# A change to a kernel

A Trainium2 kernel in raw Bass. Each change is traced through the code before it is run; then its result is given, and at the end why.

## The inputs

From the reference program:

~~~python
kernel_name = 'mk_rec_standalone_d1_rec_r8_07e430'
~~~

The reference program's inputs, by name, type and shape:

~~~text
r_dense_x: float32 [2048, 13]
r_sparse_idx: int32 [2048, 26, 4]
L0_rec_emb_tables: float32 [26, 12500, 64]
L0_rec_bot_W0: float32 [512, 13]
L0_rec_bot_b0: float32 [512]
L0_rec_bot_W1: float32 [256, 512]
L0_rec_bot_b1: float32 [256]
L0_rec_bot_W2: float32 [64, 256]
L0_rec_bot_b2: float32 [64]
L0_rec_top_W0: float32 [512, 415]
L0_rec_top_b0: float32 [512]
L0_rec_top_W1: float32 [256, 512]
L0_rec_top_b1: float32 [256]
L0_rec_top_W2: float32 [1, 256]
L0_rec_top_b2: float32 [1]
~~~

## The kernel

This version passes the check below. Lines that stand in the diff are not repeated here, as marked.

~~~python
from contextlib import ExitStack
# ... lines 2 to 52 stand in the diff
        def ps(name, shape):
# ... lines 54 to 533 stand in the diff
    import numpy as np
    import concourse.bacc as bacc
# ... lines 536 to 554 stand in the diff
        "bb0": np.asarray(L0_rec_bot_b0),
# ... lines 556 to 565 stand in the diff
        "tb2": np.asarray(L0_rec_top_b2),
    }
    arrays = {f"in_{name}": np.ascontiguousarray(a) for name, a in arrays.items()}
    nc = bacc.Bacc("TRN2", target_bir_lowering=False, num_devices=1)
    args = [nc.dram_tensor(name, a.shape, mybir.dt.from_np(a.dtype), kind="ExternalInput").ap() for name, a in arrays.items()]
    out = nc.dram_tensor("out_y", (samples, 1), F32, kind="ExternalOutput").ap()
    dlrm_kernel(nc, *args, out)
    return run_bass_kernel_spmd(nc, [arrays], core_ids=[0]).results[0]["out_y"]
~~~

## The check

Each version is built for the chip and then run in the instruction-level simulator with its race detector on. The run must end, and the outputs must be finite and agree with the reference within bounds. A version can fail by a data race, a semaphore race, a deadlock, NaN or inf, wrong values, a read of memory that it has not written, or a refusal by the build. The simulator fills memory that was never written with NaN and refuses most reads of bytes that still belong to an earlier tile. The race detector takes semaphore waits and drains, with what follows from them, as order. Queue order serves between TensorE's matmuls and transposes, except in the row-tile case below; on another engine it does not order a compute instruction's write after an earlier compute instruction's read, whatever the distance. It also counts as data races, when nothing orders them, two engines on one PSUM bank and 32-partition quadrant, reads included; two matmuls from different row tiles of one tiling mode into one bank and quadrant; and two Pool instructions in which different Q7 cores both read or both write the same 16 partitions, the cores being counted from each operand's start partition. A wait on an engine's compute instruction covers its earlier compute instructions. Most reads of SBUF or PSUM bytes last written under another tensor's name are refused, padding included.

## Change 1, to the kernel above

~~~diff
--- before.py
+++ after.py
@@ -2,51 +2,48 @@
 import concourse.bass as bass
 from concourse import mybir
 F32 = mybir.dt.float32
-BF16 = mybir.dt.bfloat16
 I32 = mybir.dt.int32
 ALU = mybir.AluOpType
 ACT = mybir.ActivationFunctionType
 AX = mybir.AxisListType
 P = 128
-Q = 32
-ACT_SAMPLES, DVE_SAMPLES = (0, 1), (2, 3)
-def dlrm_kernel(nc, dense, sparse_idx, emb, bw0, bb0, bw1, bb1, bw2, bb2, tw0x, tw0z, tb0, tw1, tb1, tw2, tb2, out):
-    dense_in, groups, lanes = dense.shape
-    samples, tables, lookups = sparse_idx.shape
+LANES = 128
+FEATURES = 512
+X_AT = 448
+ONE_AT = 447
+def feature_start(pair):
+    if pair == 12:
+        return 0
+    if pair == 11:
+        return 52
+    return 128 + sum(4 * (k + 1) for k in range(pair + 1, 11))
+def dlrm_kernel(nc, dense, sparse_idx, emb, bw0, bb0, bw1, bb1, bw2, bb2, tw0, tw1, tb1, tw2, tb2, out):
+    dense_in, samples = dense.shape
+    _, tables, lookups = sparse_idx.shape
     rows_per_table = emb.shape[1]
     dim = emb.shape[2]
-    assert lanes == P and groups * lanes == samples
     vectors = tables + 1
-    assert 2 * dim == P and vectors <= Q
+    pairs = tables // 2
+    assert pairs == 13 and tables == 2 * pairs and 2 * dim == P
+    assert X_AT + dim == FEATURES and feature_start(0) + 4 <= ONE_AT
     h1, h2 = bw0.shape[1], bw1.shape[2]
-    t1, t2 = tw0x.shape[1], tw1.shape[2]
+    t1, t2 = tw0.shape[2], tw1.shape[2]
     kb1, kb2, kt1, kt2 = h1 // P, h2 // P, t1 // P, t2 // P
     assert kb1 == kt1 == 4 and kb2 == kt2 == 2
-    column_sets = -(-vectors // 4)
-    all_sets = range(column_sets)
-    first_sets, last_sets = range(0, 4), range(4, column_sets)
-    fetched_tables = tables - 1
-    kept = tables - 1
-    pairs = -(-fetched_tables // 2)
-    assert fetched_tables == 2 * pairs - 1 and pairs == 13
-    quads = [range(0, 4), range(4, 8), range(8, 12), range(12, 13)]
-    ids_a, ids_b = 7, pairs - 7
-    turns = 8
-    fours = lanes // turns // 4
-    chunk_rows = 125
-    chunks = rows_per_table // chunk_rows
-    assert chunk_rows * chunks == rows_per_table
-    batch = 5
-    batches = chunks // batch
-    ring = 5
-    early = ring
-    assert batches == 4 * ring
-    pieces = 4
-    piece = chunks // pieces
+    chunks = FEATURES // P
+    groups = -(-samples // LANES)
+    count = [min(LANES, samples - g * LANES) for g in range(groups)]
+    full = samples // LANES
+    spans = [range(b, min(b + 4, groups - 1)) for b in range(0, groups - 1, 4)] + [range(groups - 1, groups)]
+    span_of = {g: b for b, span in enumerate(spans) for g in span}
+    def columns(span):
+        return slice(span[0] * LANES, span[0] * LANES + sum(count[g] for g in span))
+    def width(span):
+        return sum(count[g] for g in span)
+    widest = max(width(span) for span in spans)
+    per_sample = tables * lookups
     emb_rows = emb.rearrange("t r d -> (t r) d")
-    kept_rows = emb[kept].rearrange("(p c) d -> p c d", c=chunks)
-    idx_by_lane = sparse_idx.rearrange("(p g) t l -> p (g t l)", g=groups)
-    per_group = tables * lookups
+    idx_flat = sparse_idx.rearrange("b t l -> b (t l)")
     with ExitStack() as ctx:
         def sb(name, shape, dt=F32):
             return ctx.enter_context(nc.sbuf_tensor(name, shape, dt))
@@ -54,480 +51,291 @@
             return ctx.enter_context(nc.psum_tensor(name, shape, F32))
         def sem(name):
             return ctx.enter_context(nc.semaphore(name))
-        raw_idx = sb("raw_idx", [P, groups * per_group], I32)
-        row_ids = sb("row_ids", [P, tables, lookups], I32)
+        raw_idx = sb("raw_idx", [P, groups, per_sample], I32)
+        row_ids = sb("row_ids", [P, groups, tables, lookups], I32)
         base_int = sb("base_int", [P, tables, lookups], I32)
-        table_base = sb("table_base", [P, tables, lookups])
-        fetched = sb("fetched", [P, pairs, 2, lookups, dim])
-        sums = sb("sums", [P, pairs, 2, dim])
+        table_base = sb("table_base", [P, per_sample])
+        fetched = sb("fetched", [P, 2, tables, lookups, dim])
+        vec = sb("vec", [P, 2, FEATURES + tables * dim])
+        products = sb("products", [P, 2, 2 * tables * dim])
         identity = sb("identity", [P, P])
-        ones = sb("ones", [P, P])
-        zeros = sb("zeros", [P, P], BF16)
-        vec = sb("vec", [dim + 1, lanes, Q])
-        z = sb("z", [P, column_sets, lanes])
-        raw_piece = sb("raw_piece", [chunk_rows, 2, piece, dim])
-        high_mid = sb("high_mid", [chunk_rows, chunks, 2 * dim], BF16)
-        low = sb("low", [chunk_rows, chunks, dim], BF16)
-        row_int = sb("row_int", [chunk_rows, chunks], I32)
-        row_of = sb("row_of", [chunk_rows, chunks])
-        onehot = sb("onehot", [chunk_rows, ring * batch, lookups * lanes], BF16)
-        spread = sb("spread", [P, lookups, lanes])
-        mid_sums = sb("mid_sums", [dim, lookups, lanes])
-        part_sums = sb("part_sums", [dim, 3, lanes])
-        high_mid_sum = sb("high_mid_sum", [dim, lanes])
-        dense_sb = sb("dense_sb", [dense_in + 1, groups * lanes])
+        ones = sb("ones", [1, P])
+        dense_sb = sb("dense_sb", [dense_in + 1, samples])
         bw0_sb = sb("bw0_sb", [dense_in + 1, h1])
         bw1_sb = sb("bw1_sb", [P, kb1, h2])
         bb1_sb = sb("bb1_sb", [P, kb2])
         bw2_sb = sb("bw2_sb", [P, kb2, dim])
-        bb2_sb = sb("bb2_sb", [dim, 1])
-        bh1 = sb("bh1", [P, kb1, lanes])
-        bh2 = sb("bh2", [P, kb2, lanes])
-        tw0x_sb = sb("tw0x_sb", [dim + 1, t1])
-        tw0z_sb = sb("tw0z_sb", [P, column_sets, t1])
+        bb2_sb = sb("bb2_sb", [1, dim])
+        bh1 = sb("bh1", [P, kb1, widest])
+        bh2 = sb("bh2", [P, kb2, samples])
+        tw0_sb = sb("tw0_sb", [P, chunks, t1])
         tw1_sb = sb("tw1_sb", [P, kt1, t2])
         tb1_sb = sb("tb1_sb", [P, kt2])
         tw2_sb = sb("tw2_sb", [P, kt2, 1])
         tb2_sb = sb("tb2_sb", [1, 1])
-        th1 = sb("th1", [P, kt1, lanes])
-        th2 = sb("th2", [P, kt2, lanes])
-        y = sb("y", [1, lanes, groups])
-        pair_ps = ps("pair_ps", [P, 4, lanes])
-        z_ps = [ps(f"z_ps{i}", [P, fours, P]) for i in range(2)]
-        index_ps = ps("index_ps", [P, lookups, lanes])
-        high_mid_ps = ps("high_mid_ps", [P, lookups, lanes])
-        low_ps = ps("low_ps", [P, lookups, lanes])
-        first_ps = ps("first_ps", [P, kt1, lanes])
-        rest_ps = ps("rest_ps", [P, 4, lanes])
+        turned = sb("turned", [P, 2, chunks, widest])
+        th1 = sb("th1", [P, kt1, widest])
+        th2 = sb("th2", [P, kt2, widest])
+        y = sb("y", [1, samples])
+        first_ps = ps("first_ps", [P, 4, 512])
+        second_ps = ps("second_ps", [P, 2, 512])
+        turn_ps = ps("turn_ps", [P, chunks, P])
+        late_ps = ps("late_ps", [P, 512])
         idx_first = sem("idx_first")
         idx_rest = sem("idx_rest")
         bot_loaded = sem("bot_loaded")
         top_loaded = sem("top_loaded")
         base_made = sem("base_made")
-        rows_made = sem("rows_made")
         identity_made = sem("identity_made")
         consts_set = sem("consts_set")
+        pads_set = sem("pads_set")
         ids_ready = sem("ids_ready")
-        gathered = [sem(f"gathered{k}") for k in range(pairs)]
-        reduced = sem("reduced")
-        quad_done = sem("quad_done")
-        quad_copied = sem("quad_copied")
+        gathered = [[sem(f"gathered{s}_{k}") for k in range(pairs)] for s in range(2)]
+        summed = sem("summed")
+        multiplied = sem("multiplied")
+        zreduced = sem("zreduced")
         bot1_done = sem("bot1_done")
         bot1_relu = sem("bot1_relu")
         bot2_done = sem("bot2_done")
         bot2_relu = sem("bot2_relu")
         bot3_done = sem("bot3_done")
         x_ready = sem("x_ready")
-        z_done = sem("z_done")
-        z_copied_act = sem("z_copied_act")
-        z_copied_dve = sem("z_copied_dve")
+        transposed = sem("transposed")
+        turned_made = sem("turned_made")
         top1_done = sem("top1_done")
         top1_relu = sem("top1_relu")
         top2_done = sem("top2_done")
         top2_relu = sem("top2_relu")
         top3_done = sem("top3_done")
         y_ready = sem("y_ready")
-        piece_in = [sem(f"piece_in{i}") for i in range(2)]
-        high_made = sem("high_made")
-        rest_made = sem("rest_made")
-        mid_made = sem("mid_made")
-        low_made = sem("low_made")
-        spread_made = sem("spread_made")
-        index_done = sem("index_done")
-        onehot_made = sem("onehot_made")
-        onehot_used = sem("onehot_used")
-        mid_copied = sem("mid_copied")
-        parts_summed = sem("parts_summed")
-        high_mid_added = sem("high_mid_added")
-        kept_ready = sem("kept_ready")
         stored = sem("stored")
         block = ctx.enter_context(nc.Block())
-        def z_from(turn, r, q, sets):
-            columns = slice(r * Q + 4 * sets[0] + q, r * Q + 4 * sets[-1] + 4, 4)
-            return z_ps[turn % 2][r * Q:(r + 1) * Q, :, columns].rearrange("p n j -> p j n")
-        def z_to(turn, r, q, sets):
-            return z[q * Q:(q + 1) * Q, sets[0]:sets[-1] + 1, turn * 4 * fours + r:(turn + 1) * 4 * fours:4]
         @block.sync
         def _(sp):
-            sp.dma_start(raw_idx[:, 0:per_group], idx_by_lane[:, 0:per_group]).then_inc(idx_first, 16)
-            sp.dma_start(raw_idx[:, per_group:], idx_by_lane[:, per_group:]).then_inc(idx_rest, 16)
-            for n in range(pieces):
-                if n == 2:
-                    sp.dma_start(tw0x_sb[0:dim, :], tw0x).then_inc(top_loaded, 16)
-                    sp.dma_start(tw0x_sb[dim:dim + 1, :], tb0.rearrange("(a n) -> a n", a=1)).then_inc(top_loaded, 16)
-                    sp.dma_start(tw0z_sb[:, :, :], tw0z).then_inc(top_loaded, 16)
-                    sp.dma_start(tw1_sb[:, :, :], tw1).then_inc(top_loaded, 16)
-                    sp.dma_start(tb1_sb[:, :], tb1).then_inc(top_loaded, 16)
-                    sp.dma_start(tw2_sb[:, :, :], tw2).then_inc(top_loaded, 16)
-                    sp.dma_start(tb2_sb[:, :], tb2.rearrange("(a n) -> a n", a=1)).then_inc(top_loaded, 16)
-                if n >= 2:
-                    sp.wait_ge(low_made, n - 1)
-                sp.dma_start(raw_piece[:, n % 2, :, :], kept_rows[:, n * piece:(n + 1) * piece, :]).then_inc(piece_in[n % 2], 16)
-            sp.wait_ge(y_ready, groups)
-            sp.dma_start(out.rearrange("(a n) c -> a (n c)", a=1), y.rearrange("a p g -> a (p g)")).then_inc(stored, 16)
-            sp.wait_ge(stored, 16)
+            sp.dma_start(raw_idx[0:count[0], 0, :], idx_flat[0:LANES, :]).then_inc(idx_first, 16)
+            sp.dma_start(raw_idx[0:LANES, 1:full, :],
+                         idx_flat[LANES:full * LANES, :].rearrange("(g p) n -> p g n", p=LANES)).then_inc(idx_rest, 16)
+            if full < groups:
+                sp.dma_start(raw_idx[0:count[full], full, :], idx_flat[full * LANES:, :]).then_inc(idx_rest, 16)
+            sp.dma_start(tw0_sb[:, :, :], tw0).then_inc(top_loaded, 16)
+            sp.dma_start(tw1_sb[:, :, :], tw1).then_inc(top_loaded, 16)
+            sp.dma_start(tb1_sb[:, :], tb1).then_inc(top_loaded, 16)
+            sp.dma_start(tw2_sb[:, :, :], tw2).then_inc(top_loaded, 16)
+            sp.dma_start(tb2_sb[:, :], tb2.rearrange("(a n) -> a n", a=1)).then_inc(top_loaded, 16)
+            for b, span in enumerate(spans):
+                sp.wait_ge(y_ready, b + 1)
+                sp.dma_start(out[columns(span), :].rearrange("n a -> a n"), y[0:1, columns(span)]).then_inc(stored, 16)
+            sp.wait_ge(stored, 16 * len(spans))
         @block.gpsimd
         def _(pool):
             pool.iota(base_int[:, :, :], pattern=[[rows_per_table, tables], [0, lookups]], base=0,
                       channel_multiplier=0).then_inc(base_made, 1)
             pool.wait_ge(base_made, 1)
-            pool.tensor_copy(table_base[:, :, :], base_int[:, :, :]).then_inc(base_made, 1)
-            pool.iota(row_int[:, :], pattern=[[1, chunks]], base=0, channel_multiplier=chunks).then_inc(rows_made, 1)
-            pool.wait_ge(rows_made, 1)
-            pool.tensor_copy(row_of[:, :], row_int[:, :]).then_inc(rows_made, 1)
+            pool.tensor_copy(table_base[:, :], base_int[:, :, :].rearrange("p t l -> p (t l)")).then_inc(base_made, 1)
             pool.memset(identity[:, :], 0.0).then_inc(identity_made, 1)
             pool.wait_ge(identity_made, 1)
             pool.affine_select(out=identity[:, :], in_=identity[:, :], compare_op=ALU.not_equal, fill=1.0, base=0,
                                pattern=[[-1, P]], channel_multiplier=1).then_inc(identity_made, 1)
-            pool.wait_ge(rows_made, 2)
-            pool.wait_ge(identity_made, 2)
-            def gather(pair_range, end=fetched_tables):
-                for k in pair_range:
-                    for t in range(2 * k, min(2 * k + 2, end)):
+            pool.wait_ge(ids_ready, 1)
+            for g in range(groups):
+                if g == 1:
+                    pool.wait_ge(ids_ready, 2 if full == groups else 3)
+                for k in range(pairs):
+                    if g >= 2:
+                        pool.wait_ge(summed, pairs * (g - 2) + k + 1)
+                    for t in range(2 * k, 2 * k + 2):
                         for l in range(lookups):
                             pool.indirect_dma_start(
-                                out=fetched[:, k, t % 2, l, :], out_offset=None, in_=emb_rows,
-                                in_offset=bass.IndirectOffsetOnAxis(ap=row_ids[:, t, l:l + 1], axis=0),
-                            ).then_inc(gathered[k], 16)
-            pool.wait_ge(ids_ready, 1)
-            gather(range(0, ids_a))
-            pool.wait_ge(ids_ready, 2)
-            gather(range(ids_a, pairs), tables)
-            due_a = pool.alloc_register("due_a")
-            due_b = pool.alloc_register("due_b")
-            pool.reg_mov(due_a, 3)
-            with pool.Fori(1, groups):
-                pool.wait_ge(ids_ready, due_a)
-                pool.reg_add(due_b, due_a, 1)
-                gather(range(0, ids_a))
-                pool.wait_ge(ids_ready, due_b)
-                pool.reg_add(due_a, due_b, 1)
-                gather(range(ids_a, pairs))
+                                out=fetched[0:count[g], g % 2, t, l, :], out_offset=None, in_=emb_rows,
+                                in_offset=bass.IndirectOffsetOnAxis(ap=row_ids[0:count[g], g, t, l:l + 1], axis=0),
+                            ).then_inc(gathered[g % 2][k], 16)
         @block.scalar
         def _(act):
             act.dma_start(bw0_sb[1:dense_in + 1, :], bw0).then_inc(bot_loaded, 16)
             act.dma_start(bw0_sb[0:1, :], bb0.rearrange("(a n) -> a n", a=1)).then_inc(bot_loaded, 16)
-            act.dma_start(dense_sb[1:dense_in + 1, :], dense.rearrange("k g p -> k (g p)")).then_inc(bot_loaded, 16)
+            act.dma_start(dense_sb[1:dense_in + 1, :], dense).then_inc(bot_loaded, 16)
             act.dma_start(bw1_sb[:, :, :], bw1).then_inc(bot_loaded, 16)
             act.dma_start(bb1_sb[:, :], bb1).then_inc(bot_loaded, 16)
             act.dma_start(bw2_sb[:, :, :], bw2).then_inc(bot_loaded, 16)
-            act.dma_start(bb2_sb[:, :], bb2).then_inc(bot_loaded, 16)
-            for n in range(pieces):
-                part = slice(n * piece, (n + 1) * piece)
-                act.wait_ge(piece_in[n % 2], 16 * (n // 2 + 1))
-                act.activation(high_mid[:, part, 0:dim], raw_piece[:, n % 2, :, :], ACT.Copy).then_inc(high_made, 1)
-                act.wait_ge(rest_made, n + 1)
-                act.activation(high_mid[:, part, dim:2 * dim], raw_piece[:, n % 2, :, :], ACT.Copy).then_inc(mid_made, 1)
-            def copy_mid(g):
-                act.wait_ge(onehot_used, batches * g)
-                act.activation(mid_sums[:, :, :], high_mid_ps[dim:P, :, :], ACT.Copy).then_inc(mid_copied, 1)
-            def copy_quads(g, gathers, first_quad, end_quad):
-                for n in range(first_quad, end_quad):
-                    quad = quads[n]
-                    first, count = 2 * quad[0] + 1, len(quad)
-                    act.wait_ge(quad_done, len(quads) * g + (n + 1))
-                    last = act.activation(vec[0:dim, :, first:first + 2 * count:2].rearrange("p b k -> p k b"),
-                                          pair_ps[0:dim, 0:count, :], ACT.Copy)
-                    if 2 * quad[-1] + 1 < gathers:
-                        last = act.activation(vec[0:dim, :, first + 1:first + 2 * count:2].rearrange("p b k -> p k b"),
-                                              pair_ps[dim:P, 0:count, :], ACT.Copy)
-                    last.then_inc(quad_copied, 1)
-            def copy_z(begun, sets):
-                for turn in range(turns):
-                    act.wait_ge(z_done, begun + (turn + 1))
-                    for r in ACT_SAMPLES:
-                        for q in range(4):
-                            last = act.activation(z_to(turn, r, q, sets), z_from(turn, r, q, sets), ACT.Copy)
-                    last.then_inc(z_copied_act, 1)
-            def finish(g):
-                act.wait_ge(top3_done, g + 1)
-                act.activation(y[0:1, :, bass.ds(g, 1)].rearrange("a b g -> a (b g)"), rest_ps[0:1, 3, :],
-                               ACT.Sigmoid, bias=tb2_sb[0:1, 0:1]).then_inc(y_ready, 1)
-            def group(g, gathers):
-                copy_quads(g, gathers, 0, len(quads))
-                copy_mid(g + 1)
-                copy_z(turns * g, all_sets)
-                finish(g)
-            def last_group(g):
-                copy_quads(g, fetched_tables, 0, 2)
-                copy_z(turns * g, first_sets)
-                copy_quads(g, fetched_tables, 2, len(quads))
-                copy_z(turns * (g + 1), last_sets)
-                finish(g)
-            act.wait_ge(top_loaded, 16 * 7)
-            group(0, tables)
-            with act.Fori(1, groups - 1) as g:
-                group(g, fetched_tables)
-            last_group(groups - 1)
+            act.dma_start(bb2_sb[:, :], bb2.rearrange("(a n) -> a n", a=1)).then_inc(bot_loaded, 16)
+            def bottom(b):
+                n = width(spans[b])
+                act.wait_ge(bot1_done, b + 1)
+                act.activation(bh1[:, :, 0:n], first_ps[:, :, 0:n], ACT.Relu).then_inc(bot1_relu, 1)
+                act.wait_ge(bot2_done, b + 1)
+                for m in range(kb2):
+                    last = act.activation(bh2[:, m, columns(spans[b])], second_ps[:, m, 0:n], ACT.Relu,
+                                          bias=bb1_sb[:, m:m + 1])
+                last.then_inc(bot2_relu, 1)
+            def place_x(g):
+                act.wait_ge(bot3_done, g + 1)
+                if g >= 2:
+                    act.wait_ge(zreduced, pairs * (g - 1))
+                    act.wait_ge(transposed, 2 * (g - 1))
+                act.activation(vec[0:count[g], g % 2, X_AT:X_AT + dim], late_ps[0:count[g], 0:dim],
+                               ACT.Relu).then_inc(x_ready, 1)
+            def place_features(g):
+                b = span_of[g]
+                at = slice((g - spans[b][0]) * LANES, (g - spans[b][0]) * LANES + count[g])
+                act.wait_ge(transposed, 2 * g + 1)
+                if b >= 2:
+                    act.wait_ge(top1_done, b - 1)
+                act.activation(turned[:, b % 2, 1:chunks, at], turn_ps[:, 1:chunks, 0:count[g]],
+                               ACT.Copy).then_inc(turned_made, 1)
+                act.wait_ge(transposed, 2 * g + 2)
+                act.activation(turned[:, b % 2, 0, at], late_ps[:, dim:dim + count[g]], ACT.Copy).then_inc(turned_made, 1)
+            def top(b):
+                n = width(spans[b])
+                act.wait_ge(top1_done, b + 1)
+                act.activation(th1[:, :, 0:n], first_ps[:, :, 0:n], ACT.Relu).then_inc(top1_relu, 1)
+                act.wait_ge(top2_done, b + 1)
+                for m in range(kt2):
+                    last = act.activation(th2[:, m, 0:n], second_ps[:, m, 0:n], ACT.Relu, bias=tb1_sb[:, m:m + 1])
+                last.then_inc(top2_relu, 1)
+                act.wait_ge(top3_done, b + 1)
+                act.activation(y[0:1, columns(spans[b])], first_ps[0:1, 0, 0:n], ACT.Sigmoid,
+                               bias=tb2_sb[0:1, 0:1]).then_inc(y_ready, 1)
+            act.wait_ge(bot_loaded, 16 * 7)
+            bottom(0)
+            place_x(0)
+            place_x(1)
+            for b in range(1, len(spans)):
+                bottom(b)
+            act.wait_ge(top_loaded, 16 * 5)
+            for g in range(groups):
+                place_features(g)
+                if g + 2 < groups:
+                    place_x(g + 2)
+                if g == spans[span_of[g]][-1]:
+                    top(span_of[g])
         @block.vector
         def _(dve):
-            def make_ids(column, half, end=fetched_tables):
-                at = slice(0, 2 * ids_a) if half == 0 else slice(2 * ids_a, end)
-                index = raw_idx[:, bass.ds(column, per_group)].rearrange("p (t l) -> p t l", l=lookups)
-                dve.tensor_tensor(row_ids[:, at, :], index[:, at, :], table_base[:, at, :], ALU.add).then_inc(ids_ready, 1)
-            def spread_indices(column):
-                index = raw_idx[:, bass.ds(column, per_group)].rearrange("p (t l) -> p l t", l=lookups)[:, :, kept:kept + 1]
-                dve.tensor_tensor(spread[:, :, :], index.to_broadcast([P, lookups, lanes]),
-                                  identity[:, :].unsqueeze(1).to_broadcast([P, lookups, lanes]),
-                                  ALU.mult).then_inc(spread_made, 1)
-            def make_onehot(n):
-                for k in range(batch):
-                    c = n * batch + k
-                    last = dve.tensor_scalar(onehot[:, n % ring * batch + k, :],
-                                             index_ps[0:chunk_rows, :, :].rearrange("p l b -> p (l b)"),
-                                             row_of[:, c:c + 1], None, ALU.is_equal)
-                last.then_inc(onehot_made, 1)
-            def reduce(g, k, gathers, next_column):
-                tables_here = min(2, gathers - 2 * k)
-                if k < pairs - 1:
-                    dve.wait_ge(gathered[k], 16 * lookups * 2 * (g + 1))
-                else:
-                    dve.wait_ge(gathered[k], 16 * lookups * (g + 2))
-                dve.tensor_reduce(sums[:, k, 0:tables_here, :],
-                                  fetched[:, k, 0:tables_here, :, :].rearrange("p t l d -> p t d l"),
-                                  AX.X, ALU.add).then_inc(reduced, 1)
-                if next_column is not None and k == ids_a - 1:
-                    make_ids(next_column, 0)
-                if next_column is not None and k == pairs - 1:
-                    make_ids(next_column, 1)
-            def add_parts(g):
-                dve.wait_ge(mid_copied, g)
-                for n, rows in enumerate((high_mid_ps[0:dim, :, :], mid_sums[:, :, :], low_ps[0:dim, :, :])):
-                    last = dve.tensor_reduce(part_sums[:, n, :], rows.rearrange("p l b -> p b l"), AX.X, ALU.add)
-                last.then_inc(parts_summed, 1)
-                dve.wait_ge(parts_summed, g)
-                dve.tensor_tensor(high_mid_sum[:, :], part_sums[:, 0, :], part_sums[:, 1, :], ALU.add).then_inc(high_mid_added, 1)
-                dve.wait_ge(high_mid_added, g)
-                dve.tensor_tensor(vec[0:dim, :, 1 + kept], high_mid_sum[:, :], part_sums[:, 2, :], ALU.add).then_inc(kept_ready, 1)
-            def relu(g, n):
-                if n == "top1":
-                    dve.wait_ge(top1_done, g + 1)
-                    dve.tensor_scalar(th1[:, :, :], first_ps[:, :, :], 0.0, None, ALU.max).then_inc(top1_relu, 1)
-                if n == "top2":
-                    dve.wait_ge(top2_done, g + 1)
-                    for m in range(kt2):
-                        last = dve.tensor_scalar(th2[:, m, :], rest_ps[:, m, :], tb1_sb[:, m:m + 1], 0.0, ALU.add, ALU.max)
-                    last.then_inc(top2_relu, 1)
-                if n == "bot1":
-                    dve.wait_ge(bot1_done, g + 1)
-                    dve.tensor_scalar(bh1[:, :, :], first_ps[:, :, :], 0.0, None, ALU.max).then_inc(bot1_relu, 1)
-                if n == "bot2":
-                    dve.wait_ge(bot2_done, g + 1)
-                    for m in range(kb2):
-                        last = dve.tensor_scalar(bh2[:, m, :], rest_ps[:, m, :], bb1_sb[:, m:m + 1], 0.0, ALU.add, ALU.max)
-                    last.then_inc(bot2_relu, 1)
-                if n == "x":
-                    dve.wait_ge(bot3_done, g + 1)
-                    dve.tensor_scalar(vec[0:dim, :, 0], rest_ps[0:dim, 2, :], bb2_sb[:, 0:1], 0.0, ALU.add,
-                                      ALU.max).then_inc(x_ready, 1)
-            def copy_z(begun, sets):
-                for turn in range(turns):
-                    dve.wait_ge(z_done, begun + (turn + 1))
-                    for r in DVE_SAMPLES:
-                        for q in range(4):
-                            last = dve.tensor_copy(z_to(turn, r, q, sets), z_from(turn, r, q, sets))
-                    last.then_inc(z_copied_dve, 1)
-            def group(g, gathers, prepare):
-                next_column = (g + 1) * per_group
-                def ahead(first, end):
-                    for n in range(first, end) if prepare else ():
-                        dve.wait_ge(onehot_used, batches * g + (batches + n - ring + 1))
-                        make_onehot(n)
-                for k in range(4):
-                    reduce(g, k, gathers, next_column)
-                for k in range(4, 12):
-                    for n in range(early + 2 * (k - 4), min(early + 2 * (k - 4) + 2, batches)):
-                        dve.wait_ge(onehot_used, batches * g + (n - ring + 1))
-                        make_onehot(n)
-                    reduce(g, k, gathers, next_column)
-                if prepare:
-                    spread_indices((g + 2) * per_group)
-                reduce(g, pairs - 1, gathers, next_column)
-                copy_z(turns * g, all_sets)
-                add_parts(g + 1)
-                if prepare:
-                    dve.wait_ge(index_done, g + 2)
-                ahead(0, 2)
-                relu(g, "top1")
-                ahead(2, 3)
-                relu(g, "top2")
-                relu(g + 1, "bot1")
-                ahead(3, 4)
-                relu(g + 1, "bot2")
-                ahead(4, early)
-                relu(g + 1, "x")
-            def last_group(g):
-                for k in range(0, 8):
-                    reduce(g, k, fetched_tables, None)
-                copy_z(turns * g, first_sets)
-                for k in range(8, pairs):
-                    reduce(g, k, fetched_tables, None)
-                copy_z(turns * (g + 1), last_sets)
-                relu(g, "top1")
-                relu(g, "top2")
             dve.wait_ge(base_made, 2)
             dve.wait_ge(idx_first, 16)
-            make_ids(0, 0)
-            make_ids(0, 1, tables)
+            def make_ids(n, first, end):
+                dve.tensor_tensor(row_ids[0:n, first:end, :, :].rearrange("p g t l -> p g (t l)"),
+                                  raw_idx[0:n, first:end, :],
+                                  table_base[0:n, :].unsqueeze(1).to_broadcast([n, end - first, per_sample]),
+                                  ALU.add).then_inc(ids_ready, 1)
+            make_ids(count[0], 0, 1)
             dve.memset(ones[:, :], 1.0)
-            dve.memset(zeros[:, :], 0.0)
-            dve.memset(dense_sb[0:1, :], 1.0)
-            dve.memset(vec[0:dim, :, vectors:Q], 0.0)
-            dve.memset(vec[dim:dim + 1, :, 0], 1.0).then_inc(consts_set, 1)
-            dve.wait_ge(identity_made, 2)
-            dve.wait_ge(idx_rest, 16)
-            spread_indices(per_group)
-            dve.wait_ge(bot_loaded, 16 * 7)
-            relu(0, "bot1")
-            relu(0, "bot2")
-            relu(0, "x")
-            for n in range(pieces):
-                part = slice(n * piece, (n + 1) * piece)
-                raw = raw_piece[:, n % 2, :, :]
-                dve.wait_ge(high_made, n + 1)
-                dve.tensor_tensor(raw, raw, high_mid[:, part, 0:dim], ALU.subtract).then_inc(rest_made, 1)
-                dve.wait_ge(mid_made, n + 1)
-                dve.tensor_tensor(low[:, part, :], raw, high_mid[:, part, dim:2 * dim], ALU.subtract).then_inc(low_made, 1)
-            dve.wait_ge(rows_made, 2)
-            dve.wait_ge(index_done, 1)
-            for n in range(early):
-                make_onehot(n)
-            dve.wait_ge(top_loaded, 16 * 7)
-            group(0, tables, True)
-            with dve.Fori(1, groups - 2) as g:
-                group(g, fetched_tables, True)
-            group(groups - 2, fetched_tables, False)
-            last_group(groups - 1)
+            dve.memset(dense_sb[0:1, :], 1.0).then_inc(consts_set, 1)
+            dve.wait_ge(idx_rest, 16 if full == groups else 32)
+            make_ids(LANES, 1, full)
+            if full < groups:
+                make_ids(count[full], full, groups)
+            dve.memset(vec[:, :, feature_start(11) + 48:P], 0.0)
+            dve.memset(vec[:, :, feature_start(0) + 4:ONE_AT], 0.0)
+            dve.memset(vec[:, :, ONE_AT:ONE_AT + 1], 1.0).then_inc(pads_set, 1)
+            def vectors_of(g, first, end):
+                return vec[0:count[g], g % 2, X_AT + first * dim:X_AT + end * dim].rearrange("p (i d) -> p i d", d=dim)
+            def sum_lookups(g, k):
+                dve.wait_ge(gathered[g % 2][k], 16 * 2 * lookups * (g // 2 + 1))
+                dve.tensor_reduce(vectors_of(g, 2 * k + 1, 2 * k + 3),
+                                  fetched[0:count[g], g % 2, 2 * k:2 * k + 2, :, :].rearrange("p t l d -> p t d l"),
+                                  AX.X, ALU.add).then_inc(summed, 1)
+            def multiply(g, k):
+                n = 2 * k + 2
+                shape = [count[g], 2, n, dim]
+                if k == 0:
+                    dve.wait_ge(x_ready, g + 1)
+                dve.wait_ge(summed, pairs * g + k + 1)
+                dve.tensor_tensor(products[0:count[g], k % 2, 0:2 * n * dim].rearrange("p (t i d) -> p t i d", t=2, d=dim),
+                                  vectors_of(g, 0, n).unsqueeze(1).to_broadcast(shape),
+                                  vectors_of(g, n - 1, n + 1).unsqueeze(2).to_broadcast(shape),
+                                  ALU.mult).then_inc(multiplied, 1)
+            def reduce_products(g, k):
+                n = 2 * k + 2
+                if k == 0 and g >= 2:
+                    dve.wait_ge(transposed, 2 * (g - 1))
+                dve.wait_ge(multiplied, pairs * g + k + 1)
+                dve.tensor_reduce(vec[0:count[g], g % 2, feature_start(k):feature_start(k) + 2 * n],
+                                  products[0:count[g], k % 2, 0:2 * n * dim].rearrange("p (i d) -> p i d", d=dim),
+                                  AX.X, ALU.add).then_inc(zreduced, 1)
+            for g in range(groups):
+                for k in range(pairs):
+                    sum_lookups(g, k)
+                    multiply(g, k)
+                    reduce_products(g, k)
         @block.tensor
         def _(pe):
-            def bottom(g, follows):
+            def bottom(b):
+                n = width(spans[b])
+                if b > 0:
+                    pe.wait_ge(bot2_relu, b)
                 for m in range(kb1):
-                    last = pe.matmul(first_ps[:, m, :], bw0_sb[:, m * P:(m + 1) * P], dense_sb[:, bass.ds(g * lanes, lanes)],
+                    last = pe.matmul(first_ps[:, m, 0:n], bw0_sb[:, m * P:(m + 1) * P], dense_sb[:, columns(spans[b])],
                                      start=True, stop=True)
                 last.then_inc(bot1_done, 1)
-                pe.wait_ge(bot1_relu, g + 1)
-                if follows:
-                    pe.wait_ge(y_ready, g)
+                pe.wait_ge(bot1_relu, b + 1)
                 for m in range(kb2):
                     for k in range(kb1):
-                        last = pe.matmul(rest_ps[:, m, :], bw1_sb[:, k, m * P:(m + 1) * P], bh1[:, k, :],
+                        last = pe.matmul(second_ps[:, m, 0:n], bw1_sb[:, k, m * P:(m + 1) * P], bh1[:, k, 0:n],
                                          start=(k == 0), stop=(k == kb1 - 1))
                 last.then_inc(bot2_done, 1)
-                pe.wait_ge(bot2_relu, g + 1)
+            def make_x(g):
+                at = slice(g * LANES, g * LANES + count[g])
+                if g > 0:
+                    pe.wait_ge(x_ready, g)
+                if g >= 2:
+                    pe.wait_ge(turned_made, 2 * (g - 2) + 2)
                 for k in range(kb2):
-                    last = pe.matmul(rest_ps[0:dim, 2, :], bw2_sb[:, k, :], bh2[:, k, :],
-                                     start=(k == 0), stop=(k == kb2 - 1))
-                last.then_inc(bot3_done, 1)
-            def broadcast_indices(g):
-                pe.wait_ge(spread_made, g)
-                pe.matmul(index_ps[:, :, :].rearrange("p l b -> p (l b)"), ones[:, :],
-                          spread[:, :, :].rearrange("p l b -> p (l b)"), start=True, stop=True).then_inc(index_done, 1)
-            high_mid_out = high_mid_ps[:, :, :].rearrange("p l b -> p (l b)")
-            low_out = low_ps[0:dim, :, :].rearrange("p l b -> p (l b)")
-            both = ((high_mid, high_mid_out), (low, low_out))
-            def add_batch(first_chunk, slot, opens, closes):
-                for k in range(batch):
-                    for weights, rows in both:
-                        w = weights[:, bass.ds(first_chunk + k, 1), :].rearrange("p c d -> p (c d)")
-                        last = pe.matmul(rows, w, onehot[:, slot * batch + k, :],
-                                         start=(opens and k == 0), stop=(closes and k == batch - 1))
-                last.then_inc(onehot_used, 1)
-            def add_round(n, made, opens=False, closes=False):
-                for slot in range(ring):
-                    pe.wait_ge(onehot_made, made + (slot + 1))
-                    add_batch((n * ring + slot) * batch, slot, opens and slot == 0, closes and slot == ring - 1)
-            def transposes(g, n, gathers):
-                if n > 0:
-                    pe.wait_ge(quad_copied, len(quads) * g + n)
-                for k in quads[n]:
-                    pe.wait_ge(reduced, pairs * g + (k + 1))
-                    width = P if 2 * k + 1 < gathers else dim
-                    last = pe.matmul(pair_ps[0:width, k - quads[n][0], :],
-                                     sums[:, k, 0:width // dim, :].rearrange("p t d -> p (t d)"),
-                                     identity[:, :], start=True, stop=True)
-                last.then_inc(quad_done, 1)
-            def gram(begun, sets):
-                for turn in range(turns):
-                    if turn >= 2:
-                        pe.wait_ge(z_copied_act, begun + (turn - 1))
-                        pe.wait_ge(z_copied_dve, begun + (turn - 1))
-                    columns = slice(4 * sets[0], 4 * sets[-1] + 4)
-                    for n in range(fours):
-                        b = 4 * (turn * fours + n)
-                        four = vec[0:dim, b:b + 4, :]
-                        last = pe.matmul(z_ps[turn % 2][:, n, :].rearrange("p (b j) -> p b j", b=4)[:, :, columns],
-                                         four.rearrange("p b i -> p (b i)"), four[:, :, columns],
-                                         start=True, stop=True)
-                    last.then_inc(z_done, 1)
-            def top_first(begun, sets):
-                pe.wait_ge(z_copied_act, begun + turns)
-                pe.wait_ge(z_copied_dve, begun + turns)
-                for m in range(kt1):
-                    if sets[0] == 0:
-                        pe.matmul(first_ps[:, m, :], tw0x_sb[:, m * P:(m + 1) * P], vec[:, :, 0],
-                                  start=(m == 0), stop=False, skip_group_check=True)
-                    for c in sets:
-                        last = pe.matmul(first_ps[:, m, :], tw0z_sb[:, c, m * P:(m + 1) * P], z[:, c, :],
-                                         start=False, stop=(c == column_sets - 1), skip_group_check=True)
-                return last
-            def top_rest(g):
-                pe.wait_ge(top1_relu, g + 1)
+                    pe.matmul(late_ps[0:count[g], 0:dim], bh2[:, k, at], bw2_sb[:, k, :], start=(k == 0), stop=False)
+                pe.matmul(late_ps[0:count[g], 0:dim], ones[0:1, 0:count[g]], bb2_sb[0:1, :], start=False,
+                          stop=True).then_inc(bot3_done, 1)
+            def transposes(g):
+                if g > 0:
+                    pe.wait_ge(turned_made, 2 * g)
+                pe.wait_ge(zreduced, pairs * g + pairs - 2)
+                for c in range(1, chunks):
+                    last = pe.transpose(turn_ps[:, c, 0:count[g]], vec[0:count[g], g % 2, c * P:(c + 1) * P],
+                                        identity[0:count[g], 0:count[g]])
+                last.then_inc(transposed, 1)
+                pe.wait_ge(x_ready, min(g + 2, groups))
+                pe.wait_ge(zreduced, pairs * g + pairs)
+                pe.transpose(late_ps[:, dim:dim + count[g]], vec[0:count[g], g % 2, 0:P],
+                             identity[0:count[g], 0:count[g]]).then_inc(transposed, 1)
+            def top(b):
+                n = width(spans[b])
+                if b > 0:
+                    pe.wait_ge(y_ready, b)
+                pe.wait_ge(turned_made, 2 * spans[b][-1] + 1)
+                for c in (1, 2, 3, 0):
+                    if c == 0:
+                        pe.wait_ge(turned_made, 2 * spans[b][-1] + 2)
+                    for m in range(kt1):
+                        last = pe.matmul(first_ps[:, m, 0:n], tw0_sb[:, c, m * P:(m + 1) * P], turned[:, b % 2, c, 0:n],
+                                         start=(c == 1), stop=(c == 0))
+                last.then_inc(top1_done, 1)
+                pe.wait_ge(top1_relu, b + 1)
                 for m in range(kt2):
                     for k in range(kt1):
-                        last = pe.matmul(rest_ps[:, m, :], tw1_sb[:, k, m * P:(m + 1) * P], th1[:, k, :],
+                        last = pe.matmul(second_ps[:, m, 0:n], tw1_sb[:, k, m * P:(m + 1) * P], th1[:, k, 0:n],
                                          start=(k == 0), stop=(k == kt1 - 1))
                 last.then_inc(top2_done, 1)
-                pe.wait_ge(top2_relu, g + 1)
+                pe.wait_ge(top2_relu, b + 1)
                 for k in range(kt2):
-                    last = pe.matmul(rest_ps[0:1, 3, :], tw2_sb[:, k, :], th2[:, k, :],
+                    last = pe.matmul(first_ps[0:1, 0, 0:n], tw2_sb[:, k, :], th2[:, k, 0:n],
                                      start=(k == 0), stop=(k == kt2 - 1))
                 last.then_inc(top3_done, 1)
-            def group(g, gathers, prepare):
-                transposes(g, 0, gathers)
-                if gathers < tables:
-                    pe.wait_ge(kept_ready, g)
-                add_round(0, batches * g, opens=True)
-                add_round(1, batches * g + ring)
-                transposes(g, 1, gathers)
-                add_round(2, batches * g + 2 * ring)
-                add_round(3, batches * g + 3 * ring, closes=True)
-                transposes(g, 2, gathers)
-                transposes(g, 3, gathers)
-                if prepare:
-                    broadcast_indices(g + 2)
-                pe.wait_ge(x_ready, g + 1)
-                pe.wait_ge(quad_copied, len(quads) * g + len(quads))
-                gram(turns * g, all_sets)
-                top_first(turns * g, all_sets).then_inc(top1_done, 1)
-                top_rest(g)
-                bottom(g + 1, True)
-            def last_group(g):
-                transposes(g, 0, fetched_tables)
-                transposes(g, 1, fetched_tables)
-                pe.wait_ge(x_ready, g + 1)
-                pe.wait_ge(kept_ready, g)
-                pe.wait_ge(quad_copied, len(quads) * g + 2)
-                gram(turns * g, first_sets)
-                top_first(turns * g, first_sets)
-                transposes(g, 2, fetched_tables)
-                transposes(g, 3, fetched_tables)
-                pe.wait_ge(quad_copied, len(quads) * (g + 1))
-                gram(turns * (g + 1), last_sets)
-                top_first(turns * (g + 1), last_sets).then_inc(top1_done, 1)
-                top_rest(g)
             pe.wait_ge(bot_loaded, 16 * 7)
             pe.wait_ge(consts_set, 1)
-            bottom(0, False)
-            broadcast_indices(1)
-            pe.wait_ge(low_made, pieces)
-            pe.wait_ge(mid_made, pieces)
+            bottom(0)
+            pe.wait_ge(bot2_relu, 1)
+            make_x(0)
+            make_x(1)
+            for b in range(1, len(spans)):
+                bottom(b)
+            pe.wait_ge(bot2_relu, len(spans))
             pe.wait_ge(identity_made, 2)
-            pe.wait_ge(top_loaded, 16 * 7)
-            group(0, tables, True)
-            with pe.Fori(1, groups - 2) as g:
-                group(g, fetched_tables, True)
-            group(groups - 2, fetched_tables, False)
-            last_group(groups - 1)
+            pe.wait_ge(pads_set, 1)
+            pe.wait_ge(top_loaded, 16 * 5)
+            for g in range(groups):
+                transposes(g)
+                if g + 2 < groups:
+                    make_x(g + 2)
+                if g == spans[span_of[g]][-1]:
+                    top(span_of[g])
 def kernel(r_dense_x, r_sparse_idx, L0_rec_emb_tables, L0_rec_bot_W0, L0_rec_bot_b0, L0_rec_bot_W1, L0_rec_bot_b1,
            L0_rec_bot_W2, L0_rec_bot_b2, L0_rec_top_W0, L0_rec_top_b0, L0_rec_top_W1, L0_rec_top_b1, L0_rec_top_W2,
            L0_rec_top_b2):
@@ -536,19 +344,21 @@
     from concourse.bass_utils import run_bass_kernel_spmd
     samples, tables, _ = r_sparse_idx.shape
     dim = L0_rec_emb_tables.shape[2]
-    groups = samples // P
-    vectors = tables + 1
     def transposed(w):
         w = np.asarray(w)
         return w.T.reshape(w.shape[1] // P, P, w.shape[0]).transpose(1, 0, 2)
     def by_partition(b):
         return np.asarray(b).reshape(-1, P).T
     top_w0 = np.asarray(L0_rec_top_W0)
-    top_w0z = np.zeros((P, -(-vectors // 4), top_w0.shape[0]), top_w0.dtype)
-    j, i = np.tril_indices(vectors, k=-1)
-    top_w0z[Q * (j % 4) + i, j // 4, :] = top_w0[:, dim:].T
+    tw0 = np.zeros((FEATURES, top_w0.shape[0]), top_w0.dtype)
+    tw0[X_AT:X_AT + dim] = top_w0[:, :dim].T
+    tw0[ONE_AT] = np.asarray(L0_rec_top_b0)
+    for j in range(1, tables + 1):
+        k = (j - 1) // 2
+        at = feature_start(k) + ((j - 1) % 2) * (2 * k + 2)
+        tw0[at:at + j] = top_w0[:, dim + j * (j - 1) // 2:dim + j * (j + 1) // 2].T
     arrays = {
-        "dense": np.asarray(r_dense_x).reshape(P, groups, -1).transpose(2, 1, 0),
+        "dense": np.asarray(r_dense_x).T,
         "sparse_idx": np.asarray(r_sparse_idx),
         "emb": np.asarray(L0_rec_emb_tables),
         "bw0": np.asarray(L0_rec_bot_W0).T,
@@ -556,10 +366,8 @@
         "bw1": transposed(L0_rec_bot_W1),
         "bb1": by_partition(L0_rec_bot_b1),
         "bw2": transposed(L0_rec_bot_W2),
-        "bb2": np.asarray(L0_rec_bot_b2).reshape(-1, 1),
-        "tw0x": top_w0[:, :dim].T,
-        "tw0z": top_w0z,
-        "tb0": np.asarray(L0_rec_top_b0),
+        "bb2": np.asarray(L0_rec_bot_b2),
+        "tw0": tw0.reshape(FEATURES // P, P, -1).transpose(1, 0, 2),
         "tw1": transposed(L0_rec_top_W1),
         "tb1": by_partition(L0_rec_top_b1),
         "tw2": transposed(L0_rec_top_W2),
~~~

### Trace

1. Hunks in order.
- Constants and asserts: BF16 and Q go; FEATURES=512, X_AT=448, ONE_AT=447, `feature_start`, `spans`, `columns` and `width` arrive.
- Tensors: `fetched` gets two group slots. `vec` is now sample-major, [P, 2, 512+tables*dim]. `products`, `turned` and `tw0_sb` are new; `bh2` covers all samples. PSUM is `first_ps`, `second_ps`, `turn_ps`, `late_ps`.
- Semaphores: `gathered` is 2×13; `pads_set`, `summed`, `multiplied`, `zreduced`, `transposed`, `turned_made` are new.
- Sync: index loads, five top loads, one store per span. Pool: unrolled gathers. Scalar: all relus, x, turned copies, sigmoid. Vector: ids, pads, sums, products. Tensor: bottom, x, transposes, top.
- Host: `dense` transposed plainly, `tw0` packed, `bb2` flat.

2. Sizes. The old assert `groups * lanes == samples` held on passing inputs, so every count is 128, full == groups and the remainder branches are dead. tables=26 and dim=64. PSUM: `first_ps` 4 banks, `second_ps` 2, `turn_ps` 4*128*4 = 2048 B (1), `late_ps` 1. That is 8 of 8. SBUF depends on samples. The old one-bank `index_ps` bounds lookups at 4; then `fetched` is 53,248 B, `products` 26,624, `vec` 17,408, `turned` 16,384. The fixed part is near 155 KB, plus about 22.5 B per sample. At 2048 samples this is about 201 KB, below the roughly 213,000 B usable. A residual risk remains for larger inputs.

3. Feature packing. Do ranges overlap or leave NaN gaps? Pair 12 fills 0..52 (2n=52). Pair 11 starts at 52 with 48, ending at 100. `memset(vec[:, :, feature_start(11) + 48:P], 0.0)` fills 100..128. Pair 10 starts at 128 with 44, pair 9 at 172, and pair 0 at 128+260=388, ending at 392. The second memset fills 392..447, the one sits at 447, x at 448..512. Every column read by the transposes has a writer, in both slots.

4. Host weights. For j=2k+1 the row is `feature_start(k)` with j entries; the n-th entry (self product) gets weight zero. For j=2k+2 the offset is n=2k+2 with n entries. On the device, `vectors_of(g, n - 1, n + 1)` gives vectors 2k+1 and 2k+2, multiplied by 0..n-1, with t outermost. This matches. The slice `dim + j*(j-1)//2` is the row-major lower-triangle order that `tril_indices` used. Top bias is in row ONE_AT. The argument order of `arrays` matches the signature. Sample order is g*128+p in indices, dense and output alike.

5. Ids and gathers. `make_ids(count[0], 0, 1)` raises `ids_ready` to 1, and `make_ids(LANES, 1, full)` to 2 after `idx_rest` 16, from its one DMA. Pool waits 1, then 2 at g=1. For g=2, k=0 it waits `summed` 1, for g=3, k=12 `summed` 26: the reader of that slot is done. Could increments of g+2 meet g's wait on `gathered`? They are issued only after `sum_lookups(g,k)` completed, itself after the full count 32*lookups*(g//2+1). Closed.

6. Vector hazards. `multiply(g,k)` rewrites `products[k%2]`, last read by the reduce of k-2, and queue order does not cover that. Its `dve.wait_ge(summed, pairs * g + k + 1)` names a later Vector instruction than that reduce, so the wait covers it; across groups, k=0 after k=12 is covered equally. `sum_lookups(g,k)` rewrites vectors read by multiplies of g-2: Vector already waited `multiplied` for all of those. The reduce waits `multiplied` for its RAW. Feature columns of g are rewritten after `transposed` 2*(g-1), which is both transposes of g-2. Vectors at 512 and above are never read by TensorE. Both multiply inputs start at partition 0, so the quadrant warning does not bite. The second input needs three free dims; the Trainium skill lists the tensor_tensor form as three 3-D patterns, and the passing reduce already used p t d l.

7. Bottom. `bot_loaded` counts 7 DMAs and both waits ask 112. `consts_set` covers `ones` and row 0 of `dense_sb`. For b>0 the PE waits `bot2_relu` b, so `first_ps` and `second_ps` were read. ScalarE rewriting `bh1` for b=1 waits `bot1_done` 2, which is after the PE reads of span 0. `make_x(0)` and `make_x(1)` need samples 0..255 of `bh2`: with groups at least 3 (the old loops needed this) span 0 holds both, and `bot2_relu` 1 suffices. ScalarE runs bottom(0), x0, x1, bottom(1), in the same order as PE. No cycle.

8. `late_ps` is shared by x (columns 0..63) and chunk 0 (64..191). make_x(1) waits `x_ready` 1. transposes(0) waits `x_ready` min(2, groups), so x1 is read. make_x(2) waits `x_ready` 2 and `turned_made` 2, so the turned copy of g=0 is done. At the last g the min caps at groups, reached by place_x(groups-1). The x accumulation of three matmuls starts with start=True and closes before any transpose can clear the bank bits. No bank conflict and no broken group.

9. `turn_ps`: transposes(g) waits `turned_made` 2g, covering both copies of g-1. Chunks 1..3 need pairs 0..10: `zreduced` 13g+11. Is x present in chunk 3? Vector waited `x_ready` g+1 before its multiplies, so the order follows through `zreduced`. Chunk 0 waits 13g+13. `pads_set` and `identity_made` are waited before the loop.

10. place_x(2) writes slot 0: `zreduced` 13 (all readers of x0 done) and `transposed` 2. Both hold after place_features(0). Does this starve Vector? Group 2 needs `x_ready` 3, supplied before any top; group 1's work does not need it. Progress is possible on all engines for middle and last groups.

11. Top. `turned[b%2]` is reused at b=2 after `top1_done` 1, i.e. top(0)'s reads. PE waits `turned_made` 2*last+1 for chunks 1..3, then +2 for chunk 0. Each m has its own bank, start at c==1 and stop at c==0. top3 writes `first_ps` bank 0 after `top2_relu`, issued behind ScalarE's read of it; the next top waits `y_ready` b. `second_ps`, `th1` and `th2` are guarded by the relu and done counts; early `second_ps` use was closed by `bot2_relu`. `top_loaded` 5 DMAs matches 80. Stores wait `y_ready` b+1 on disjoint columns, and the final wait is the full total.

12. ScalarE Relu without a bias argument relies on the builder's default, whose lines are not printed; nothing shown refuses it. Four-bank reads are at most 2048 elements, under the 4K PSUM limit.

13. Weighing: no printed line yields a fault. The riskiest new access is the shared `late_ps` bank, closed by `pe.wait_ge(x_ready, min(g + 2, groups))` with `turned_made` in make_x; next is the `products` reuse, closed by the `summed` wait. SBUF space remains the main doubt. The forecast is a pass.

Verdict before the run: it passes the check (chance of passing: 88 in 100).

### Result

The version passed the check. It also gave the right result on a Trainium2 chip.

## Why change 1 passed

A near version failed with a data race:

~~~text
PsumBankConflict: PSUM bank conflict (core 0): PE WRITE(turn_ps) and the earlier Activation READ(turn_ps) both use PSUM bank 6, partitions 0-31, and nothing orders them: the earlier instruction is Activation instruction #25 and engine PE is only synchronized with Activation instructions through #24.
Prior Instruction I-5297 : ACT Activation wait:S[transposed]>=1 out=[dt.float32@turned_set+512:[[4096, 128], [512, 3], [1, 128]]] in=[dt.float32@turn_ps_set+128:[[512, 128], [1, 384]], 0, 1, 0] func=ActivationFunctionType.Copy  update:S[turned_made]++1
[cut]
~~~

From that version to this one (the hunks that bear on the fault; 2 others are left out):

~~~diff
--- before.py
+++ after.py
@@ -184,5 +184,5 @@
                                ACT.Copy).then_inc(turned_made, 1)
                 act.wait_ge(transposed, 2 * g + 2)
-                act.activation(turned[:, b % 2, 0, at], turn_ps[:, 0, 0:count[g]], ACT.Copy).then_inc(turned_made, 1)
+                act.activation(turned[:, b % 2, 0, at], late_ps[:, dim:dim + count[g]], ACT.Copy).then_inc(turned_made, 1)
             def top(b):
                 n = width(spans[b])
@@ -278,7 +278,9 @@
                 if g > 0:
                     pe.wait_ge(x_ready, g)
+                if g >= 2:
+                    pe.wait_ge(turned_made, 2 * (g - 2) + 2)
                 for k in range(kb2):
-                    pe.matmul(x_ps[0:count[g], 0:dim], bh2[:, k, at], bw2_sb[:, k, :], start=(k == 0), stop=False)
-                pe.matmul(x_ps[0:count[g], 0:dim], ones[0:1, 0:count[g]], bb2_sb[0:1, :], start=False,
+                    pe.matmul(late_ps[0:count[g], 0:dim], bh2[:, k, at], bw2_sb[:, k, :], start=(k == 0), stop=False)
+                pe.matmul(late_ps[0:count[g], 0:dim], ones[0:1, 0:count[g]], bb2_sb[0:1, :], start=False,
                           stop=True).then_inc(bot3_done, 1)
             def transposes(g):
@@ -290,6 +292,7 @@
                                         identity[0:count[g], 0:count[g]])
                 last.then_inc(transposed, 1)
+                pe.wait_ge(x_ready, min(g + 2, groups))
                 pe.wait_ge(zreduced, pairs * g + pairs)
-                pe.transpose(turn_ps[:, 0, 0:count[g]], vec[0:count[g], g % 2, 0:P],
+                pe.transpose(late_ps[:, dim:dim + count[g]], vec[0:count[g], g % 2, 0:P],
                              identity[0:count[g], 0:count[g]]).then_inc(transposed, 1)
             def top(b):
~~~

The easiest break was between the two transpose stages of one group. After `last.then_inc(transposed, 1)`, ScalarE may read `turn_ps[:, 1:chunks, 0:count[g]]` while TensorE issues the chunk 0 transpose. The near version wrote that to `turn_ps[:, 0, 0:count[g]]`. Its message names this bank conflict: PE WRITE(turn_ps) against an Activation READ(turn_ps) at offset 128, three chunks wide, in bank 6, with PE synchronized only through Activation #24, not #25. Disjoint columns do not help. The message and the PSUM page give the rule: two engines on one bank and quadrant need an order.

Here chunk 0 goes to `late_ps[:, dim:dim + count[g]]`, another bank, so the live read and the write do not meet. That bank also holds x, so the diff adds two waits. `pe.wait_ge(x_ready, min(g + 2, groups))` puts ScalarE's read of x for group g+1 before the transpose. `pe.wait_ge(turned_made, 2 * (g - 2) + 2)` in `make_x` puts the chunk 0 copy of g-2 before the next x. Bank 6 is rewritten only after `pe.wait_ge(turned_made, 2 * g)`. Dropping either of the two `late_ps` waits would likely bring a conflict back; not run.

The trace in hindsight. The forecast was right. Step 8 decided it: it walked `late_ps` through x0, x1, chunk 0 and x2 and closed each handover with a printed wait. Step 9 closed `turn_ps` only against the previous group. It did not state that the chunk 0 write must stay out of bank 6 while chunks 1 to 3 are copied, which is what the near version broke. Recounted: pair 0 ends at 392, the waits are 13g+11 and 13g+13, and PSUM fills 8 banks. Step 2's space was an estimate and step 12 rested on builder defaults not shown; the pass settles both for this input.

To carry over. When one engine transposes into PSUM in stages while another copies out the earlier stage, check that the later stage writes another bank or waits for that copy. If it moves to a shared bank, check a wait for every handover there.
